# A change to a kernel

A Trainium2 kernel in raw Bass for eight cores. Each change is traced through the code before it is run; then its result is given, and at the end why.

## The inputs

From the reference program:

~~~python
kernel_name = 'mk_conv_preact_d4_conv_nhwc256_r4_4f69e1'
~~~

The reference program's inputs, by name, type and shape, before any split over the cores:

~~~text
x: float32 [2, 64, 64, 64]
L0_conv_kernel: float32 [3, 3, 2, 32, 64]
L0_conv_bias: float32 [64]
L1_conv_W: float32 [64, 64]
L2_conv_W: float32 [64, 64]
L3_conv_W_in: float32 [256, 64]
L3_conv_conv_w: float32 [128, 1, 4]
L3_conv_conv_b: float32 [128]
L3_conv_W_out: float32 [64, 128]
~~~

## The kernel

This version passes the check below. Parts that the changes do not touch are left out, as marked.

~~~python
from contextlib import ExitStack
import concourse.bass as bass
from concourse import mybir
F32 = mybir.dt.float32
F16 = mybir.dt.float16
U32 = mybir.dt.uint32
ALU = mybir.AluOpType
ACT = mybir.ActivationFunctionType
CORES = 8
B, IMG, C = 2, 64, 64
SHARES = CORES // B
T = IMG * IMG
HALVES = 2
HC = HALVES * C
HT = T // HALVES
HROWS = IMG // HALVES
QT = T // SHARES
SEAMS = SHARES
CTX = C // 2
LAYERS = 2
BANK = 512
CHUNKS = HT // BANK
TILES = T // 128
HTILES = HT // 128
DI = 128
TAPS = 4
GN_EPS = 1e-5
SIM_EPS = 1e-12
XN_SCALE = 256.0
P_SCALE = 2.0 ** 14
RELU_SCALE = P_SCALE ** 0.5 / XN_SCALE ** 2
T_SCALE = 16.0
EXPONENT = 0x7F800000
STEP_TILES = 4
GROUPS = T // BANK
PCOLS = STEP_TILES * BANK
COLUMNS = 2
QUAD = 32
QUADS = 128 // QUAD
def blocks_in_order():
    order = []
    for g in range(0, GROUPS, COLUMNS):
        own = range(g, g + COLUMNS)
        inner = [(a, q) for a in own for q in own if q <= a]
        if g:
            inner.sort(key=lambda block: block[0] == block[1])
            order += inner + [(a, q) for a in range(g + COLUMNS, GROUPS) for q in own]
        else:
            order += [(a, q) for q in own for a in range(q, CHUNKS)]
            order += [(a, q) for a in range(CHUNKS, GROUPS) for q in own]
    return order
BLOCKS = blocks_in_order()
STEPS = len(BLOCKS)
QUARTERED = [step for step, (a, g) in enumerate(BLOCKS) if a == g and COLUMNS <= g < GROUPS - COLUMNS]
TURNED = [step for step, (a, g) in enumerate(BLOCKS) if a != g or step in QUARTERED]
HALF_BANK = BANK // 2
HALF_TILES = STEP_TILES // 2
QUARTER = HALF_TILES * HALF_BANK
QUARTERED_COLS = PCOLS - QUARTER
AHEAD, MORE_AHEAD = 2, 3
TURN_LAG = 2
R_SLOTS, P_SLOTS, Q_SLOTS, TURN_SLOTS = 3, 4, 3, 4
PAIRS = (0, 2)
Y_BANKS, Z_BANKS = (4, 5), (6, 7)
PARTIALS = [(g, a) for g in range(0, GROUPS, COLUMNS) for a in range(g + COLUMNS, GROUPS)]
def is_turned(step):
    return step in TURNED
def columns_of(step, tile):
    return HALF_BANK if step in QUARTERED and tile < HALF_TILES else BANK
def tiles_of(weights, step, e):
    if step not in QUARTERED:
        return weights[:, e * 2 * BANK:(e + 1) * 2 * BANK].rearrange("p (z c n) -> p z c n", z=HALF_TILES, c=2)
    if e == 0:
        return weights[:, 0:QUARTER].rearrange("p (z c n) -> p z c n", z=HALF_TILES, c=1)
    return weights[:, QUARTER:QUARTERED_COLS].rearrange("p (c z n) -> p z c n", z=HALF_TILES, c=2)
def made_cols(step):
    return slice(0, QUARTERED_COLS if step in QUARTERED else PCOLS)
def turned_before(step):
    return sum(k < step for k in TURNED)
def similar_until(step):
    return min(step + AHEAD + (step >= MORE_AHEAD), STEPS - 1) + 1
def squared_by_dve(step):
    return step == 0
def steps_done(kind, layer, step, others=False):
    return sum((kind(i) != others) * (layer + (i <= step)) for i in range(STEPS))
def partial_of(step):
    a, g = BLOCKS[step]
    first = g - g % COLUMNS
    return PARTIALS.index((first, a)) if a >= first + COLUMNS else None
def sum_order():
    order = []
    for step in range(STEPS + TURN_LAG):
        if is_turned(step - TURN_LAG):
            a, g = BLOCKS[step - TURN_LAG]
            n = partial_of(step - TURN_LAG)
            order.append(("turned", step - TURN_LAG, ("y", a) if n is None else ("z", n)))
        if step < STEPS:
            order.append(("direct", step, ("y", BLOCKS[step][1])))
    return order
SUMS = sum_order()
FIRST_SUM = {to: (kind, step) for kind, step, to in reversed(SUMS)}
LAST_SUM = {to: (kind, step) for kind, step, to in SUMS}
EMPTIED = [[] for _ in range(STEPS)]
for kind, step, to in SUMS:
    if LAST_SUM[to] == (kind, step):
        EMPTIED[min(step + (TURN_LAG if kind == "turned" else 0) + 1, STEPS - 1)].append(to)
def group_of(to):
    return PARTIALS[to[1]][1] if to[0] == "z" else to[1]
LAST_TO = ("y", GROUPS - 1)
LAST_BANKS = (Y_BANKS[(GROUPS - 1) % len(Y_BANKS)], PAIRS[0])
LAST_ADDED = {group_of(to): to for added in EMPTIED for to in added}
FIRST_KEYS = {a: step for step, (a, g) in reversed(list(enumerate(BLOCKS)))}
FIRST_QUERIES = {g: step for step, (a, g) in reversed(list(enumerate(BLOCKS)))}
NORMED = (3, 2, 0, 1)
VALUES_ORDER = (3, 2, 0, 1)
SQUARED_BY_ACT = (slice(0, BANK), slice(BANK, 2 * BANK), slice(2 * BANK, 2 * BANK + BANK // 2))
SQUARED_BY_DVE = (slice(3 * BANK, HT), slice(2 * BANK + BANK // 2, 3 * BANK))
LOW_AHEAD_OF_POOL = 2
SPREAD_PLACES = ((4, 0), (0, 0), (4, 1), (4, 2))
SPREAD_TOGETHER = (2, 3)
def spread_place(i, tile):
    first, at = SPREAD_PLACES[i]
    return first + tile, slice(at * 128, (at + 1) * 128)
VBATCH = 4
VALUE_BATCHES = HTILES // VBATCH
ROWS = BANK // IMG
LEAD = TAPS
STRIP_ROWS = HROWS + 2
TAP_ROWS = {0: 0, 2: CTX, 1: 2 * CTX}
CENTRE_ROW = 3 * CTX
NORM_PACK = 4
LAST_ROW = (HTILES // NORM_PACK - 1) * HALVES
CONST_WIDTHS = (128, HC, 128, LAST_ROW + 32, SEAMS)
START_WARM = 13
STRIPS_SHARED = 2
PLACED_WIDTHS = (3 * C, LAYERS * HC, 1)
WARM_PRODUCTS = ((0, 8), (10, 3), (6, 8), (10, 12))
OWN = 4
PIECE = QT // OWN
def half_of(h):
    return slice(h * C, (h + 1) * C)
def chunk(n):
    return slice(n * BANK, (n + 1) * BANK)
SHARED_COLS = [chunk(n) for n in range(CHUNKS - 1)] + [
    slice(HT - BANK, HT - BANK // 2), slice(HT - BANK // 2, HT)]
WITHIN_HALVES = (slice(0, BANK // 2), slice(BANK // 2, BANK))
SPARE_BANK = 5
def conv_bank(n, within):
    return SPARE_BANK if n == CHUNKS - 1 and within.start >= BANK // 2 else n
def own_piece(n):
    return slice(n * PIECE, (n + 1) * PIECE)
def strip_part(n):
    return 0 if n == 0 else n * ROWS + 2, (n + 1) * ROWS + 2
STRIP_INNER = slice(1, IMG - 1)
STRIP_EDGES = (
# ... lines 156 to 159 left out
class Chain:
    def __init__(self, eng, sem):
        self.eng, self.sem, self.n = eng, sem, 0
    def link(self, ins):
        self.n += 1
        ins.then_inc(self.sem, 1)
        self.eng.wait_ge(self.sem, self.n)
def build(nc, x, x_strips, constants, placed_weights, w_in, dw_w, dw_b, w_out, out):
    with ExitStack() as ctx:
        def sb(name, shape, dt=F32):
            return ctx.enter_context(nc.sbuf_tensor(name, shape, dt))
        def sem(name):
            return ctx.enter_context(nc.semaphore(name))
        X = sb("X", [HC, HT])
        Xn = sb("Xn", [HC, HT])
        Hn, Hsq = sb("Hn", [HC, HT]), sb("Hsq", [HC, HT])
        XS = sb("XS", [128, T], F16)
        XR = sb("XR", [128, T], F16)
        consts = sb("consts", [128, sum(CONST_WIDTHS)])
        starts = [sum(CONST_WIDTHS[:i]) for i in range(len(CONST_WIDTHS))]
        ident, quad_mean, strip_mean, tile_rows, mask = (
            consts[:, a:a + n] for a, n in zip(starts, CONST_WIDTHS))
# ... lines 182 to 184 left out
        w_diag = placed[:, 3 * C:3 * C + LAYERS * HC].rearrange("p (l n) -> p l n", n=HC)
        conv_bias = placed[:, 3 * C + LAYERS * HC:]
        conv_seam = sb("conv_seam", [128, 2, SEAMS, C])
        w_sq = sb("w_sq", [HC, LAYERS, HC])
        w_pow = sb("w_pow", [HC, LAYERS, HC])
        w_scaled = sb("w_scaled", [HC, LAYERS, HC])
        y_unscale = sb("y_unscale", [HC, LAYERS])
# ... lines 192 to 210 left out
        dev2 = sb("dev2", [HC, 1])
        eps, unread = sb("eps", [HC, 1]), sb("unread", [HC, 1])
        gvar = sb("gvar", [HC, 1])
        gstd = sb("gstd", [HC, 1])
        rstd0 = sb("rstd0", [HC, 1])
        newton = sb("newton", [HC, 1])
        rhalf = sb("rhalf", [HC, 1])
# ... lines 218 to 221 left out
        n2, nrm, nrt, inv = (sb(n, [128, 128]) for n in ("n2", "nrm", "nrt", "inv"))
        TW = sb("TW", [128, HALVES, HTILES, C])
# ... lines 224 to 232 left out
        before = sb("before", [HC, TAPS - 1])
# ... lines 234 to 236 left out
        Yg = [Hsq[:, own_piece(n)] for n in range(OWN)]
        PS = ctx.enter_context(nc.psum_tensor("PS", [128, 8, BANK], F32))
        def value_sums(v):
            return PS[:, v, :].rearrange("p (k h d) -> p h k d", h=HALVES, d=C)
        consts_loaded, placed_loaded, ssm_w_loaded = (
            sem(n) for n in ("consts_loaded", "placed_loaded", "ssm_w_loaded"))
        x_loaded = [sem(f"x_loaded{n}") for n in range(CHUNKS)]
# ... lines 244 to 246 left out
        dve_step = sem("dve_step")
        wsq_ready, wnorm_ready, wstd_in, wstd_ready, wscaled_ready = (
            sem(n) for n in ("wsq_ready", "wnorm_ready", "wstd_in", "wstd_ready", "wscaled_ready"))
        wgate_ready, gate_lo_ready = sem("wgate_ready"), sem("gate_lo_ready")
        wtaps_ready, wtapsT_ready, w_last_ready = sem("wtaps_ready"), sem("wtapsT_ready"), sem("w_last_ready")
        stats_ready, gmean_ready, dev2_ready, gvar_ready, std_ready, norm_ready = (
            sem(n) for n in ("stats_ready", "gmean_ready", "dev2_ready", "gvar_ready", "std_ready", "norm_ready"))
        strip_dve_ready, strip_act_ready, conv_ready, x_updated = (
            sem(n) for n in ("strip_dve_ready", "strip_act_ready", "conv_ready", "x_updated"))
        h_ready, hsq_ready, hsq_dve_ready, n2_ready, n2max_ready, nrm_ready, inv_ready = (
            sem(n) for n in ("h_ready", "hsq_ready", "hsq_dve_ready", "n2_ready", "n2max_ready", "nrm_ready", "inv_ready"))
        bc_ready, xn_ready = sem("bc_ready"), sem("xn_ready")
        hi_ready = [sem(f"hi{h}_ready") for h in range(HALVES)]
        lo_ready = [sem(f"lo{h}_ready") for h in range(HALVES)]
        first_hi_crossed, first_lo_crossed = sem("first_hi_crossed"), sem("first_lo_crossed")
        keys_moved = [sem(f"keys{i}_moved") for i in range(CHUNKS)]
        queries_moved = [None] + [sem(f"queries{i}_moved") for i in range(1, GROUPS)]
        t_ready, tw_ready = sem("t_ready"), sem("tw_ready")
# ... lines 265 to 269 left out
        def wait_squared(eng, layer, step):
            if squared_by_dve(step):
                eng.wait_ge(whole_ready, steps_done(squared_by_dve, layer, step))
            else:
                eng.wait_ge(sq_done, steps_done(squared_by_dve, layer, step, others=True))
        def nth_turned(layer, step):
            return layer * len(TURNED) + turned_before(step)
        def wait_turned(eng, n):
            eng.wait_ge(turned[n % TURN_SLOTS], 16 * QUADS * (n // TURN_SLOTS + 1))
        def wait_weights_used(eng, layer, step):
            if is_turned(step):
                eng.wait_ge(quads_turned, nth_turned(layer, step) + 1)
            eng.wait_ge(pv_done, layer * STEPS + step + 1)
        def wait_summed(eng, layer, to):
            kind, step = LAST_SUM[to]
            if kind == "turned":
                eng.wait_ge(turned_used, nth_turned(layer, step) + 1)
            else:
                eng.wait_ge(pv_done, layer * STEPS + step + 1)
# ... lines 289 to 295 left out
        def _(sp):
# ... lines 297 to 308 left out
            for layer in range(LAYERS):
# ... lines 310 to 314 left out
                for i in range(CHUNKS):
                    cols = chunk(CHUNKS + i)
                    sp.wait_ge(hi_ready[1], layer * CHUNKS + i + 1)
                    sp.dma_start(XS[0:C, cols], XR[C:HC, cols]).then_inc(keys_moved[i], 16)
                    sp.wait_ge(lo_ready[1], layer * CHUNKS + i + 1)
                    sp.dma_start(XR[0:C, cols], XS[C:HC, cols]).then_inc(queries_moved[CHUNKS + i], 16)
                for step in TURNED:
                    n = nth_turned(layer, step)
# ... lines 323 to 336 left out
        def _(pool):
# ... lines 338 to 347 left out
            for side, ky in enumerate((0, 2)):
                for k in range(SEAMS):
                    nc.gpsimd.tensor_tensor(conv_seam[:, side, k, :], conv_w[:, ky, :],
                                            mask[:, k:k + 1].to_broadcast([128, C]), ALU.mult).then_inc(seam_w_ready, 1)
            nc.gpsimd.tensor_tensor(w_sq[:], w_diag, w_diag, ALU.mult).then_inc(wsq_ready, 1)
            rows = half_of(1)
            for layer in range(LAYERS):
                pool.wait_ge(lo_ready[0], layer * CHUNKS + LOW_AHEAD_OF_POOL)
                for i in range(CHUNKS):
                    cols, at = chunk(i), chunk(CHUNKS + i)
                    pool.wait_ge(xn_ready, layer * CHUNKS + i + 1)
                    one = ones[rows, 0:1].to_broadcast([C, BANK])
                    nc.gpsimd.tensor_tensor(XR[rows, at], Xn[rows, cols], one, ALU.mult).then_inc(hi_ready[1], 1)
                    pool.wait_ge(hi_ready[1], layer * CHUNKS + i + 1)
                    nc.gpsimd.tensor_tensor(XS[rows, at], Xn[rows, cols], XR[rows, at], ALU.subtract).then_inc(
                        lo_ready[1], 1)
            other = half_of(1)
# ... lines 365 to 373 left out
        def _(act):
            def group_std(done):
                act.wait_ge(gmean_ready, done)
                nc.scalar.activation(dev2[:], PS[:, 6, 0:1], ACT.Square, bias=mv[:, 0:1], scale=-1.0).then_inc(dev2_ready, 1)
                act.wait_ge(gvar_ready, done)
                nc.scalar.activation(gstd[:], PS[:, 4, 0:1], ACT.Sqrt, bias=eps[:]).then_inc(std_ready, 1)
            act.wait_ge(eps_ready, 1)
            nc.scalar.activation(unread[:], eps[:], ACT.Sqrt)
            group_std(1)
            act.wait_ge(norm_ready, 1)
            for n in range(CHUNKS):
# ... lines 385 to 388 left out
                    ins = nc.scalar.activation(part, part, ACT.Identity, bias=nshift[:], scale=rstd[:])
                ins.then_inc(strip_act_ready, 1)
            act.wait_ge(wstd_in, 1)
            nc.scalar.activation(w_pow[:], w_pow[:], ACT.Sqrt).then_inc(wstd_ready, 1)
            for layer in range(LAYERS):
                if layer == 1:
                    act.wait_ge(wtapsT_ready, 1)
# ... lines 396 to 402 left out
                for cols in SQUARED_BY_ACT:
                    nc.scalar.activation(Hsq[:, cols], X[:, cols], ACT.Square, bias=nshift[:],
                                         scale=rstd[:]).then_inc(hsq_ready, 1)
                for n, v in enumerate(VALUES_ORDER):
                    if n == 1:
                        act.wait_ge(n2max_ready, layer + 1)
                        nc.scalar.activation(nrm[:], n2[:], ACT.Sqrt).then_inc(nrm_ready, 1)
                    act.wait_ge(t_ready, layer * VALUE_BATCHES + n + 1)
                    nc.scalar.activation(TW[:, :, v * VBATCH:(v + 1) * VBATCH, :], value_sums(v), ACT.Copy).then_inc(
                        tw_ready, 1)
                def high_part(i):
                    act.wait_ge(xn_ready, layer * CHUNKS + i + 1)
                    cols = chunk(i)
                    nc.scalar.activation(XS[0:C, cols], Xn[0:C, cols], ACT.Copy).then_inc(hi_ready[0], 1)
                    if i == 0:
                        nc.scalar.activation(XR[C:HC, cols], Xn[0:C, cols], ACT.Copy).then_inc(first_hi_crossed, 1)
                def relu(step, parts=range(2)):
                    at = layer * STEPS + step
                    if at >= R_SLOTS:
                        wait_squared(act, *divmod(at - R_SLOTS, STEPS))
                    for e in parts:
                        bank = PAIRS[(at * 2 + e) % len(PAIRS)]
                        act.wait_ge(s_ready, at * 2 + e + 1)
                        cols = columns_of(step, e * HALF_TILES)
                        nc.scalar.activation(tiles_of(Rr[at % R_SLOTS], step, e),
                                             PS[:, bank:bank + 2, 0:cols].rearrange("p z (c n) -> p z c n", n=HALF_BANK),
                                             ACT.Relu, scale=RELU_SCALE).then_inc(relu_done, 1)
                def square(step):
                    at = layer * STEPS + step
                    act.wait_ge(relu_done, at * 2 + 2)
                    if at >= P_SLOTS:
                        wait_weights_used(act, *divmod(at - P_SLOTS, STEPS))
                    cols = made_cols(step)
                    nc.scalar.activation(Pp[at % P_SLOTS][:, cols], Rr[at % R_SLOTS][:, cols], ACT.Square).then_inc(sq_done, 1)
                for i in range(CHUNKS - 1):
                    high_part(i)
                relu(0, [0])
                high_part(CHUNKS - 1)
                relu(0, [1])
                for step in range(STEPS):
                    if step + 1 < STEPS:
# ... lines 444 to 450 left out
            for n in range(OWN):
                nc.scalar.activation(seq[C:2 * C, LEAD + n * PIECE:LEAD + (n + 1) * PIECE], X[own, own_piece(n)],
                                     ACT.Identity, bias=nshift[own, :], scale=rstd[own, :]).then_inc(seq_second_ready, 1)
            for n in range(OWN):
                act.wait_ge(uz_ready, n + 1)
# ... lines 456 to 459 left out
        def _(dve):
            link = Chain(dve, dve_step).link
            nc.vector.memset(eps[:], GN_EPS).then_inc(eps_ready, 1)
            for n in range(CHUNKS):
                dve.wait_ge(x_loaded[n], 16)
                ins = nc.vector.bn_stats(bn[:, n, :], X[:, chunk(n)])
            link(ins)
            def group_norm(done, mean_column=0, entries=len(SHARED_COLS)):
                nc.vector.bn_aggr(mv[:], bn[:, 0:entries, :].rearrange("p n s -> p (n s)")).then_inc(stats_ready, 1)
                dve.wait_ge(dev2_ready, done)
                nc.vector.tensor_copy(gmean[:], PS[:, 6, mean_column:mean_column + 1])
                dve.wait_ge(std_ready, done)
                nc.vector.reciprocal(rstd0[:], gstd[:])
                link(nc.vector.tensor_scalar(gvar[:], PS[:, 4, 0:1], GN_EPS, None, ALU.add))
                nc.vector.scalar_tensor_tensor(out=newton[:], in0=rstd0[:], scalar=rstd0[:, 0:1], in1=gvar[:],
                                               op0=ALU.mult, op1=ALU.mult)
                nc.vector.tensor_scalar(rhalf[:], rstd0[:], -0.5, None, ALU.mult)
# ... lines 477 to 480 left out
                nc.vector.scalar_tensor_tensor(out=nshift[:], in0=newton[:], scalar=-3.0, in1=mhalf[:],
                                               op0=ALU.add, op1=ALU.mult).then_inc(norm_ready, 1)
            def normalised(out_, in_, rows):
                return nc.vector.tensor_scalar(out_, in_, gmean[rows, 0:1], rstd[rows, 0:1], ALU.subtract, ALU.mult)
            def normalise_strips(n):
                dve.wait_ge(strip_loaded[n], 16)
                first, end = strip_part(n)
                if n < STRIPS_SHARED:
                    part = strip[0][:, first:end, STRIP_INNER]
                    normalised(part, part, slice(0, HC))
                for rows, edge in STRIP_EDGES:
                    part = strips[rows, :, first:end, edge]
                    ins = normalised(part, part, rows)
                ins.then_inc(strip_dve_ready, 1)
            def add_conv(n, cols):
                within = slice(cols.start - n * BANK, cols.stop - n * BANK)
                nc.vector.scalar_tensor_tensor(out=X[:, cols], in0=PS[:, conv_bank(n, within), within],
                                               scalar=conv_bias, in1=X[:, cols], op0=ALU.add,
                                               op1=ALU.add).then_inc(x_updated, 1)
            def scale_value_weights():
                flat = "p l n -> p (l n)"
                dve.wait_ge(wnorm_ready, 1)
                nc.vector.tensor_scalar(w_pow[:].rearrange(flat), PS[:, 4, 0:LAYERS * HC], 1e-30, None,
                                        ALU.max).then_inc(wstd_in, 1)
                dve.wait_ge(wstd_ready, 1)
                bits = w_pow[:].rearrange(flat).bitcast(U32)
                link(nc.vector.tensor_scalar(bits, bits, EXPONENT, None, ALU.bitwise_and))
                mirrored = w_sq[:].rearrange(flat).bitcast(U32)
                link(nc.vector.tensor_scalar(mirrored, bits, EXPONENT, None, ALU.bitwise_xor))
                nc.vector.scalar_tensor_tensor(out=w_scaled[:], in0=w_diag, scalar=T_SCALE / 2, in1=w_sq[:],
                                               op0=ALU.mult, op1=ALU.mult).then_inc(wscaled_ready, 1)
            def output_scales():
                dve.wait_ge(wscaled_ready, 1)
                for l in range(LAYERS):
                    ins = nc.vector.scalar_tensor_tensor(out=w_sq[:, l, :], in0=w_pow[:, l, :],
                                                         scalar=1.0 / (T_SCALE * P_SCALE), in1=ident,
                                                         op0=ALU.mult, op1=ALU.mult)
                link(ins)
                link(nc.vector.tensor_reduce(out=y_unscale[:], in_=w_sq[:], axis=mybir.AxisListType.X, op=ALU.add))
            def last_weights():
                dve.wait_ge(ssm_w_loaded, 16 * 4)
                for i in range(TAPS):
                    ins = nc.vector.tensor_scalar(w_taps_nat[:, i, :], w_in_nat[:, 0, :], dw[:, TAPS - 1 - i:TAPS - i], None,
                                                  ALU.mult)
                ins.then_inc(wtaps_ready, 1)
                gate = w_in_nat[:, 1, :]
                link(nc.vector.scalar_tensor_tensor(out=gate_abs[:], in0=gate, scalar=-1.0, in1=gate, op0=ALU.mult,
                                                    op1=ALU.max))
                link(nc.vector.tensor_reduce(out=gate_max[:], in_=gate_abs[:], axis=mybir.AxisListType.X, op=ALU.max))
                link(nc.vector.tensor_scalar(gate_pow[:], gate_max[:], 1e-30, None, ALU.max))
                bits = gate_pow[:].bitcast(U32)
                link(nc.vector.tensor_scalar(bits, bits, EXPONENT, None, ALU.bitwise_and))
                link(nc.vector.reciprocal(gate_inv[:], gate_pow[:]))
                nc.vector.tensor_scalar(gate_unscale[:], gate_pow[:], 1.0 / (T_SCALE * XN_SCALE), None, ALU.mult)
                nc.vector.tensor_scalar(gate_nat[:], gate, gate_inv[:, 0:1], T_SCALE, ALU.mult, ALU.mult).then_inc(
                    wgate_ready, 1)
            def split_gate():
                dve.wait_ge(w_last_ready, 1)
                for half in (half_of(0), half_of(1)):
                    nc.vector.tensor_tensor(gate_lo[half, :], gate_t[:], gate_hi[0:C, :], ALU.subtract).then_inc(
                        gate_lo_ready, 1)
# ... lines 542 to 555 left out
            for layer in range(LAYERS):
                group_norm(layer + 2)
                dve.wait_ge(norm_ready, layer + 2)
                for n, i in enumerate(NORMED):
                    if n == CHUNKS - 1:
                        dve.wait_ge(n2_ready, layer + 1)
                        nc.vector.tensor_scalar(n2[:], PS[:, 7, 0:128], SIM_EPS, None, ALU.max).then_inc(n2max_ready, 1)
                    normalised(Hn[:, chunk(i)], X[:, chunk(i)], slice(0, HC)).then_inc(h_ready, 1)
                    if n < len(SQUARED_BY_DVE):
                        cols = SQUARED_BY_DVE[n]
                        dve.wait_ge(h_ready, layer * len(NORMED) + n + 1)
                        nc.vector.tensor_tensor(Hsq[:, cols], Hn[:, cols], Hn[:, cols], ALU.mult).then_inc(hsq_dve_ready, 1)
                dve.wait_ge(nrm_ready, layer + 1)
                link(nc.vector.reciprocal(nrm[:], nrm[:]))
                link(nc.vector.scalar_tensor_tensor(out=nrt[:], in0=nrm[:], scalar=-0.5 * XN_SCALE, in1=nrm[:],
                                                    op0=ALU.mult, op1=ALU.mult))
                link(nc.vector.tensor_tensor(nrt[:], nrt[:], n2[:], ALU.mult))
                nc.vector.scalar_tensor_tensor(out=inv[:], in0=nrt[:], scalar=1.5 * XN_SCALE, in1=nrm[:],
                                               op0=ALU.add, op1=ALU.mult).then_inc(inv_ready, 1)
                def unit_vectors(i):
                    dve.wait_ge(bc_ready, layer * CHUNKS + i + 1)
                    (bank, cols), (last, _) = spread_place(i, 0), spread_place(i, STEP_TILES - 1)
                    Xn_i, Hn_i = (of[:, chunk(i)].rearrange("p (k n) -> p k n", n=128) for of in (Xn, Hn))
                    nc.vector.tensor_tensor(Xn_i, PS[:, bank:last + 1, cols], Hn_i, ALU.mult).then_inc(xn_ready, 1)
                def low_part(i):
                    rows, cols = half_of(0), chunk(i)
                    dve.wait_ge(hi_ready[0], layer * CHUNKS + i + 1)
                    nc.vector.tensor_tensor(XS[C:HC, cols], Xn[rows, cols], XS[rows, cols], ALU.subtract).then_inc(
                        lo_ready[0], 1)
                    if i == 0:
                        dve.wait_ge(lo_ready[0], layer * CHUNKS + 1)
                        nc.vector.tensor_copy(XR[rows, cols], XS[C:HC, cols]).then_inc(first_lo_crossed, 1)
                unit_vectors(0)
                unit_vectors(1)
                for i in range(CHUNKS):
                    low_part(i)
                    if i + 2 < CHUNKS:
                        unit_vectors(i + 2)
                def turn_quads(step):
                    at, n = layer * STEPS + step, nth_turned(layer, step)
                    wait_squared(dve, layer, step)
                    if n >= Q_SLOTS:
                        wait_turned(dve, n - Q_SLOTS)
                    tiles, first = (HALF_TILES, QUARTER) if step in QUARTERED else (STEP_TILES, 0)
                    squares = tiles * tiles * 128
                    nc.vector.transpose(
                        Pq[n % Q_SLOTS][:, 0:squares].rearrange("p (b j k r) -> p k j b r", b=QUADS, j=tiles, k=tiles),
                        Pp[at % P_SLOTS][:, first:first + squares].rearrange("p (k j r b) -> p k j b r", k=tiles, j=tiles,
                                                                             b=QUADS)
                    ).then_inc(quads_turned, 1)
                def whole_square(step):
                    at = layer * STEPS + step
                    dve.wait_ge(relu_done, at * 2 + 2)
                    if at >= P_SLOTS:
                        wait_weights_used(dve, *divmod(at - P_SLOTS, STEPS))
                    cols = made_cols(step)
                    relu = Rr[at % R_SLOTS][:, cols]
                    nc.vector.tensor_tensor(Pp[at % P_SLOTS][:, cols], relu, relu, ALU.mult).then_inc(whole_ready, 1)
                def add_to_image(group, bank, freed, part, within=slice(0, BANK)):
                    nonlocal added
                    first = group % CHUNKS * BANK
# ... lines 617 to 626 left out
                def add_sums(group):
                    wait_summed(dve, layer, ("y", group))
                    for part in range(2):
                        add_to_image(group, Y_BANKS[group % len(Y_BANKS)], y_used, part)
                def add_partial(n):
                    wait_summed(dve, layer, ("z", n))
                    for part in range(2):
                        add_to_image(PARTIALS[n][1], Z_BANKS[n % len(Z_BANKS)], z_used, part)
                def statistics(n):
                    return nc.vector.bn_stats(bn[:, n, :], X[:, SHARED_COLS[n]])
                def add_last_halves():
                    for n, within in enumerate(WITHIN_HALVES):
                        if n == 0:
                            dve.wait_ge(last_half_summed, layer + 1)
                        else:
                            dve.wait_ge(turned_used, (layer + 1) * len(TURNED))
                        for part in range(2):
                            add_to_image(GROUPS - 1, LAST_BANKS[n], y_used if n else None, part, within)
                        dve.wait_ge(x_added, added)
                        ins = statistics(CHUNKS - 1 + n)
                    return ins
# ... lines 648 to 684 left out
            def into_image(n):
                dve.wait_ge(o_ready, n + 1)
                nc.vector.tensor_tensor(X[own, own_piece(n)], PS[0:C, 4 + n, 0:PIECE], X[own, own_piece(n)],
                                        ALU.add).then_inc(x_final, 1)
# ... lines 689 to 696 left out
        def _(pe):
            mm = nc.tensor.matmul
            def keep_warm(products):
                for _ in range(products):
                    mm(PS[:, 7, 0:128], ones[:], ones[:], start=True, stop=True)
            def group_means(done, means=quad_mean):
                keep_warm(WARM_PRODUCTS[done - 1][0])
                pe.wait_ge(stats_ready, done)
                ins = mm(PS[:, 6, 0:1], quad_mean, mv[:, 0:1], start=True, stop=True)
                if means is not quad_mean:
                    ins = mm(PS[:, 6, 1:2], means, mv[:, 0:1], start=True, stop=True)
                ins.then_inc(gmean_ready, 1)
                mm(PS[:, 4, 0:1], means, mv[:, 1:2], start=True, stop=False)
                pe.wait_ge(dev2_ready, done)
                mm(PS[:, 4, 0:1], means, dev2[:], start=False, stop=True).then_inc(gvar_ready, 1)
                keep_warm(WARM_PRODUCTS[done - 1][1])
            pe.wait_ge(ones_ready, 1)
# ... lines 714 to 717 left out
            for n in range(CHUNKS):
# ... lines 719 to 724 left out
                def operand(h, ky, cols):
                    first = n * ROWS + ky + cols.start // IMG
                    return strip[h][:, first:first + (cols.stop - cols.start) // IMG, :].rearrange("p r w -> p (r w)")
                def taps(h, ky, cols, weights, start=False, stop=False):
                    return mm(PS[half_of(h), conv_bank(n, cols), cols], weights, operand(h, ky, cols), start=start, stop=stop)
                for cols in [slice(0, BANK)] if n < CHUNKS - 1 else WITHIN_HALVES:
# ... lines 731 to 744 left out
                if n == 0:
                    pe.wait_ge(wsq_ready, 1)
                    mm(PS[:, 4, 0:LAYERS * HC], ones[:], w_sq[:].rearrange("p l n -> p (l n)"), start=True,
                       stop=True).then_inc(wnorm_ready, 1)
            def transpose_last_weights():
                pe.wait_ge(wtaps_ready, 1)
                for s in range(2):
                    nc.tensor.transpose(PS[:, 3, s * DI:(s + 1) * DI],
                                        w_taps_nat[:, 2 * s:2 * s + 2, :].rearrange("d t c -> d (t c)"), ident)
                pe.wait_ge(wgate_ready, 1)
                nc.tensor.transpose(PS[0:C, 3, 2 * DI:3 * DI], gate_nat[:], ident)
                nc.tensor.transpose(PS[:, 3, 3 * DI:3 * DI + C], w_out_nat[:], ident[0:C, 0:C]).then_inc(
                    wtapsT_ready, 1)
            for layer in range(LAYERS):
# ... lines 759 to 761 left out
                def values(v):
                    for i in range(VBATCH):
                        k = v * VBATCH + i
                        ins = mm(PS[:, v, i * HC:(i + 1) * HC],
                                 Hn[:, k * 128:(k + 1) * 128], w_scaled[:, layer, :], start=True, stop=True)
                    ins.then_inc(t_ready, 1)
                def spread(i):
                    for k in range(STEP_TILES):
                        bank, cols = spread_place(i, k)
                        rows = slice(k * 32, (k + 1) * 32)
                        ins = mm(PS[:, bank, cols], row_of[rows, i * STEP_TILES + k, :], inv[rows, :], start=True, stop=True)
                    return ins
# ... lines 774 to 777 left out
                def wait_normed(v):
                    pe.wait_ge(h_ready, layer * len(NORMED) + NORMED.index(v) + 1)
                def squared_norms(cols, start=False, stop=False):
                    for k in range(cols.start // 128, cols.stop // 128):
                        at = LAST_ROW - k // NORM_PACK * HALVES
                        rows = slice(k % NORM_PACK * 32, (k % NORM_PACK + 1) * 32)
                        ins = mm(PS[rows, 7, 0:128], tile_rows[:, at:at + 32], Hsq[:, k * 128:(k + 1) * 128],
                                 start=start, stop=stop)
                    return ins
# ... lines 787 to 791 left out
                for n in range(2):
                    pe.wait_ge(hsq_ready, layer * len(SQUARED_BY_ACT) + n + 1)
                    squared_norms(SQUARED_BY_ACT[n], start=(n == 0))
                pe.wait_ge(hsq_dve_ready, layer * len(SQUARED_BY_DVE) + 1)
                squared_norms(SQUARED_BY_DVE[0])
                pe.wait_ge(hsq_ready, (layer + 1) * len(SQUARED_BY_ACT))
                squared_norms(SQUARED_BY_ACT[2], stop=True)
                pe.wait_ge(hsq_dve_ready, (layer + 1) * len(SQUARED_BY_DVE))
                squared_norms(SQUARED_BY_DVE[1], stop=True).then_inc(n2_ready, 1)
                for v in other_values:
                    wait_normed(v)
                    values(v)
                pe.wait_ge(inv_ready, layer + 1)
                spread(0).then_inc(bc_ready, 1)
                pe.wait_ge(tw_ready, (layer + 1) * VALUE_BATCHES)
                spread(1).then_inc(bc_ready, 1)
                pe.wait_ge(xn_ready, layer * CHUNKS + 1)
                for i in SPREAD_TOGETHER:
                    ins = spread(i)
                ins.then_inc(bc_ready, len(SPREAD_TOGETHER))
                def similarities(step):
                    a, g = BLOCKS[step]
                    at = layer * STEPS + step
                    if step == FIRST_KEYS[a]:
                        half, i = divmod(a, CHUNKS)
                        pe.wait_ge(lo_ready[half], layer * CHUNKS + i + 1)
                        if half == 1:
                            pe.wait_ge(keys_moved[i], (layer + 1) * 16)
                    if step == FIRST_QUERIES[g]:
                        if g == 0:
                            pe.wait_ge(first_hi_crossed, layer + 1)
                            pe.wait_ge(first_lo_crossed, layer + 1)
                        else:
                            pe.wait_ge(queries_moved[g], (layer + 1) * (32 if g < CHUNKS else 16))
                    for jj in range(STEP_TILES):
                        pair = at * 2 + jj // 2
                        bank = PAIRS[pair % len(PAIRS)] + jj % 2
                        if jj % 2 == 0 and step * 2 + jj // 2 >= len(PAIRS):
                            pe.wait_ge(relu_done, pair - len(PAIRS) + 1)
                        j = a * STEP_TILES + jj
                        keys, cols = XS[:, j * 128:(j + 1) * 128], columns_of(step, jj)
                        queries = slice(g * BANK, g * BANK + cols)
                        mm(PS[:, bank, 0:cols], keys, XS[:, queries], start=True, stop=False)
                        ins = mm(PS[:, bank, 0:cols], keys, XR[:, queries], start=False, stop=True)
                        if jj % 2 == 1:
                            ins.then_inc(s_ready, 1)
                def values_of(group, tile):
                    return divmod(group * STEP_TILES + tile, HTILES)
                def wait_bank(kind, step, to):
                    if FIRST_SUM[to] != (kind, step):
                        return
                    if to[0] == "z":
                        n = layer * len(PARTIALS) + to[1]
                        if n >= len(Z_BANKS):
                            pe.wait_ge(z_used, n - len(Z_BANKS) + 1)
                    else:
                        n = layer * GROUPS + to[1]
                        if n >= len(Y_BANKS):
                            pe.wait_ge(y_used, n - len(Y_BANKS) + 1)
                def weighted_sums(step):
                    a, g = BLOCKS[step]
# ... lines 853 to 918 left out
            def out_product(n):
                pe.wait_ge(gated_ready, n + 1)
                mm(PS[0:C, 4 + n, 0:PIECE], w_outT[:], Yg[n], start=True, stop=True).then_inc(o_ready, 1)
# ... lines 922 to 935 left out
_WEIGHTS = ['L3_conv_W_in', 'L3_conv_conv_w', 'L3_conv_conv_b', 'L3_conv_W_out']
def kernel(**inputs):
# ... lines 938 to 961 left out
    bias = _np.concatenate([conv_b] * HALVES)[:, None]
    placed = _np.concatenate([taps.reshape(128, -1), diagonal.reshape(HC, -1), bias], axis=1).astype(x.dtype)
    cores = []
    for core in range(CORES):
# ... lines 966 to 982 left out
    args = [nc.dram_tensor(name, a.shape, _mybir.dt.from_np(a.dtype), kind="ExternalInput").ap()
            for name, a in cores[0].items()]
    args.append(nc.dram_tensor("out_0_dram", (C, QT), _mybir.dt.float32, kind="ExternalOutput").ap())
# ... lines 986 to 990 left out
~~~

## The check

Each version is built for the chip and then run in the instruction-level simulator with its race detector on. The run must end, and the outputs must be finite and agree with the reference within bounds. A version can fail by a data race, a semaphore race, a deadlock, NaN or inf, wrong values, a read of memory that it has not written, or a refusal by the build. The simulator fills memory that was never written with NaN and refuses most reads of bytes that still belong to an earlier tile.

## Change 1, to the kernel above

~~~diff
--- before.py
+++ after.py
@@ -116,11 +116,10 @@
 SQUARED_BY_ACT = (slice(0, BANK), slice(BANK, 2 * BANK), slice(2 * BANK, 2 * BANK + BANK // 2))
 SQUARED_BY_DVE = (slice(3 * BANK, HT), slice(2 * BANK + BANK // 2, 3 * BANK))
 LOW_AHEAD_OF_POOL = 2
-SPREAD_PLACES = ((4, 0), (0, 0), (4, 1), (4, 2))
-SPREAD_TOGETHER = (2, 3)
+SPREAD_BANK = 4
+VALUES_BEHIND_SPREAD = 1
 def spread_place(i, tile):
-    first, at = SPREAD_PLACES[i]
-    return first + tile, slice(at * 128, (at + 1) * 128)
+    return SPREAD_BANK + tile, slice(i * 128, (i + 1) * 128)
 VBATCH = 4
 VALUE_BATCHES = HTILES // VBATCH
 ROWS = BANK // IMG
@@ -211,7 +210,6 @@
         dev2 = sb("dev2", [HC, 1])
         eps, unread = sb("eps", [HC, 1]), sb("unread", [HC, 1])
         gvar = sb("gvar", [HC, 1])
-        gstd = sb("gstd", [HC, 1])
         rstd0 = sb("rstd0", [HC, 1])
         newton = sb("newton", [HC, 1])
         rhalf = sb("rhalf", [HC, 1])
@@ -237,7 +235,7 @@
         Yg = [Hsq[:, own_piece(n)] for n in range(OWN)]
         PS = ctx.enter_context(nc.psum_tensor("PS", [128, 8, BANK], F32))
         def value_sums(v):
-            return PS[:, v, :].rearrange("p (k h d) -> p h k d", h=HALVES, d=C)
+            return PS[:, VALUES_ORDER.index(v), :].rearrange("p (k h d) -> p h k d", h=HALVES, d=C)
         consts_loaded, placed_loaded, ssm_w_loaded = (
             sem(n) for n in ("consts_loaded", "placed_loaded", "ssm_w_loaded"))
         x_loaded = [sem(f"x_loaded{n}") for n in range(CHUNKS)]
@@ -376,9 +374,9 @@
                 act.wait_ge(gmean_ready, done)
                 nc.scalar.activation(dev2[:], PS[:, 6, 0:1], ACT.Square, bias=mv[:, 0:1], scale=-1.0).then_inc(dev2_ready, 1)
                 act.wait_ge(gvar_ready, done)
-                nc.scalar.activation(gstd[:], PS[:, 4, 0:1], ACT.Sqrt, bias=eps[:]).then_inc(std_ready, 1)
+                nc.scalar.activation(rstd0[:], PS[:, 4, 0:1], ACT.Abs_reciprocal_sqrt, bias=eps[:]).then_inc(std_ready, 1)
             act.wait_ge(eps_ready, 1)
-            nc.scalar.activation(unread[:], eps[:], ACT.Sqrt)
+            nc.scalar.activation(unread[:], eps[:], ACT.Abs_reciprocal_sqrt)
             group_std(1)
             act.wait_ge(norm_ready, 1)
             for n in range(CHUNKS):
@@ -389,7 +387,7 @@
                     ins = nc.scalar.activation(part, part, ACT.Identity, bias=nshift[:], scale=rstd[:])
                 ins.then_inc(strip_act_ready, 1)
             act.wait_ge(wstd_in, 1)
-            nc.scalar.activation(w_pow[:], w_pow[:], ACT.Sqrt).then_inc(wstd_ready, 1)
+            nc.scalar.activation(w_pow[:], w_pow[:], ACT.Abs_reciprocal_sqrt).then_inc(wstd_ready, 1)
             for layer in range(LAYERS):
                 if layer == 1:
                     act.wait_ge(wtapsT_ready, 1)
@@ -403,13 +401,16 @@
                 for cols in SQUARED_BY_ACT:
                     nc.scalar.activation(Hsq[:, cols], X[:, cols], ACT.Square, bias=nshift[:],
                                          scale=rstd[:]).then_inc(hsq_ready, 1)
-                for n, v in enumerate(VALUES_ORDER):
+                def copy_values(n):
+                    v = VALUES_ORDER[n]
                     if n == 1:
                         act.wait_ge(n2max_ready, layer + 1)
-                        nc.scalar.activation(nrm[:], n2[:], ACT.Sqrt).then_inc(nrm_ready, 1)
+                        nc.scalar.activation(nrm[:], n2[:], ACT.Abs_reciprocal_sqrt).then_inc(nrm_ready, 1)
                     act.wait_ge(t_ready, layer * VALUE_BATCHES + n + 1)
                     nc.scalar.activation(TW[:, :, v * VBATCH:(v + 1) * VBATCH, :], value_sums(v), ACT.Copy).then_inc(
                         tw_ready, 1)
+                for n in range(VALUE_BATCHES - VALUES_BEHIND_SPREAD):
+                    copy_values(n)
                 def high_part(i):
                     act.wait_ge(xn_ready, layer * CHUNKS + i + 1)
                     cols = chunk(i)
@@ -434,10 +435,13 @@
                         wait_weights_used(act, *divmod(at - P_SLOTS, STEPS))
                     cols = made_cols(step)
                     nc.scalar.activation(Pp[at % P_SLOTS][:, cols], Rr[at % R_SLOTS][:, cols], ACT.Square).then_inc(sq_done, 1)
-                for i in range(CHUNKS - 1):
-                    high_part(i)
+                high_part(0)
+                for n in range(VALUE_BATCHES - VALUES_BEHIND_SPREAD, VALUE_BATCHES):
+                    copy_values(n)
+                high_part(1)
                 relu(0, [0])
-                high_part(CHUNKS - 1)
+                high_part(2)
+                high_part(3)
                 relu(0, [1])
                 for step in range(STEPS):
                     if step + 1 < STEPS:
@@ -468,9 +472,9 @@
                 nc.vector.bn_aggr(mv[:], bn[:, 0:entries, :].rearrange("p n s -> p (n s)")).then_inc(stats_ready, 1)
                 dve.wait_ge(dev2_ready, done)
                 nc.vector.tensor_copy(gmean[:], PS[:, 6, mean_column:mean_column + 1])
+                dve.wait_ge(gvar_ready, done)
+                link(nc.vector.tensor_scalar(gvar[:], PS[:, 4, 0:1], GN_EPS, None, ALU.add))
                 dve.wait_ge(std_ready, done)
-                nc.vector.reciprocal(rstd0[:], gstd[:])
-                link(nc.vector.tensor_scalar(gvar[:], PS[:, 4, 0:1], GN_EPS, None, ALU.add))
                 nc.vector.scalar_tensor_tensor(out=newton[:], in0=rstd0[:], scalar=rstd0[:, 0:1], in1=gvar[:],
                                                op0=ALU.mult, op1=ALU.mult)
                 nc.vector.tensor_scalar(rhalf[:], rstd0[:], -0.5, None, ALU.mult)
@@ -507,16 +511,16 @@
                 link(nc.vector.tensor_scalar(bits, bits, EXPONENT, None, ALU.bitwise_and))
                 mirrored = w_sq[:].rearrange(flat).bitcast(U32)
                 link(nc.vector.tensor_scalar(mirrored, bits, EXPONENT, None, ALU.bitwise_xor))
-                nc.vector.scalar_tensor_tensor(out=w_scaled[:], in0=w_diag, scalar=T_SCALE / 2, in1=w_sq[:],
+                nc.vector.scalar_tensor_tensor(out=w_scaled[:], in0=w_diag, scalar=T_SCALE * 2, in1=w_pow[:],
                                                op0=ALU.mult, op1=ALU.mult).then_inc(wscaled_ready, 1)
             def output_scales():
                 dve.wait_ge(wscaled_ready, 1)
                 for l in range(LAYERS):
-                    ins = nc.vector.scalar_tensor_tensor(out=w_sq[:, l, :], in0=w_pow[:, l, :],
-                                                         scalar=1.0 / (T_SCALE * P_SCALE), in1=ident,
+                    ins = nc.vector.scalar_tensor_tensor(out=w_pow[:, l, :], in0=w_sq[:, l, :],
+                                                         scalar=1.0 / (4 * T_SCALE * P_SCALE), in1=ident,
                                                          op0=ALU.mult, op1=ALU.mult)
                 link(ins)
-                link(nc.vector.tensor_reduce(out=y_unscale[:], in_=w_sq[:], axis=mybir.AxisListType.X, op=ALU.add))
+                link(nc.vector.tensor_reduce(out=y_unscale[:], in_=w_pow[:], axis=mybir.AxisListType.X, op=ALU.add))
             def last_weights():
                 dve.wait_ge(ssm_w_loaded, 16 * 4)
                 for i in range(TAPS):
@@ -566,7 +570,6 @@
                         dve.wait_ge(h_ready, layer * len(NORMED) + n + 1)
                         nc.vector.tensor_tensor(Hsq[:, cols], Hn[:, cols], Hn[:, cols], ALU.mult).then_inc(hsq_dve_ready, 1)
                 dve.wait_ge(nrm_ready, layer + 1)
-                link(nc.vector.reciprocal(nrm[:], nrm[:]))
                 link(nc.vector.scalar_tensor_tensor(out=nrt[:], in0=nrm[:], scalar=-0.5 * XN_SCALE, in1=nrm[:],
                                                     op0=ALU.mult, op1=ALU.mult))
                 link(nc.vector.tensor_tensor(nrt[:], nrt[:], n2[:], ALU.mult))
@@ -585,12 +588,9 @@
                     if i == 0:
                         dve.wait_ge(lo_ready[0], layer * CHUNKS + 1)
                         nc.vector.tensor_copy(XR[rows, cols], XS[C:HC, cols]).then_inc(first_lo_crossed, 1)
-                unit_vectors(0)
-                unit_vectors(1)
                 for i in range(CHUNKS):
+                    unit_vectors(i)
                     low_part(i)
-                    if i + 2 < CHUNKS:
-                        unit_vectors(i + 2)
                 def turn_quads(step):
                     at, n = layer * STEPS + step, nth_turned(layer, step)
                     wait_squared(dve, layer, step)
@@ -762,7 +762,7 @@
                 def values(v):
                     for i in range(VBATCH):
                         k = v * VBATCH + i
-                        ins = mm(PS[:, v, i * HC:(i + 1) * HC],
+                        ins = mm(PS[:, VALUES_ORDER.index(v), i * HC:(i + 1) * HC],
                                  Hn[:, k * 128:(k + 1) * 128], w_scaled[:, layer, :], start=True, stop=True)
                     ins.then_inc(t_ready, 1)
                 def spread(i):
@@ -798,17 +798,18 @@
                 squared_norms(SQUARED_BY_ACT[2], stop=True)
                 pe.wait_ge(hsq_dve_ready, (layer + 1) * len(SQUARED_BY_DVE))
                 squared_norms(SQUARED_BY_DVE[1], stop=True).then_inc(n2_ready, 1)
-                for v in other_values:
+                for v in other_values[:-VALUES_BEHIND_SPREAD]:
                     wait_normed(v)
                     values(v)
                 pe.wait_ge(inv_ready, layer + 1)
                 spread(0).then_inc(bc_ready, 1)
-                pe.wait_ge(tw_ready, (layer + 1) * VALUE_BATCHES)
-                spread(1).then_inc(bc_ready, 1)
+                for v in other_values[-VALUES_BEHIND_SPREAD:]:
+                    wait_normed(v)
+                    values(v)
                 pe.wait_ge(xn_ready, layer * CHUNKS + 1)
-                for i in SPREAD_TOGETHER:
+                for i in range(1, CHUNKS):
                     ins = spread(i)
-                ins.then_inc(bc_ready, len(SPREAD_TOGETHER))
+                ins.then_inc(bc_ready, CHUNKS - 1)
                 def similarities(step):
                     a, g = BLOCKS[step]
                     at = layer * STEPS + step
@@ -817,21 +818,25 @@
                         pe.wait_ge(lo_ready[half], layer * CHUNKS + i + 1)
                         if half == 1:
                             pe.wait_ge(keys_moved[i], (layer + 1) * 16)
-                    if step == FIRST_QUERIES[g]:
-                        if g == 0:
-                            pe.wait_ge(first_hi_crossed, layer + 1)
-                            pe.wait_ge(first_lo_crossed, layer + 1)
-                        else:
-                            pe.wait_ge(queries_moved[g], (layer + 1) * (32 if g < CHUNKS else 16))
+                    if step == FIRST_QUERIES[g] and g:
+                        pe.wait_ge(queries_moved[g], (layer + 1) * (32 if g < CHUNKS else 16))
                     for jj in range(STEP_TILES):
                         pair = at * 2 + jj // 2
                         bank = PAIRS[pair % len(PAIRS)] + jj % 2
                         if jj % 2 == 0 and step * 2 + jj // 2 >= len(PAIRS):
                             pe.wait_ge(relu_done, pair - len(PAIRS) + 1)
+                        if step == 0 and jj % 2 == 0:
+                            pe.wait_ge(tw_ready, layer * VALUE_BATCHES + PAIRS[pair % len(PAIRS)] + 2)
                         j = a * STEP_TILES + jj
                         keys, cols = XS[:, j * 128:(j + 1) * 128], columns_of(step, jj)
                         queries = slice(g * BANK, g * BANK + cols)
                         mm(PS[:, bank, 0:cols], keys, XS[:, queries], start=True, stop=False)
+                        if step == 0 and jj == 0:
+                            continue
+                        if step == 0 and jj == 1:
+                            pe.wait_ge(first_hi_crossed, layer + 1)
+                            pe.wait_ge(first_lo_crossed, layer + 1)
+                            mm(PS[:, bank - 1, 0:cols], XS[:, (j - 1) * 128:j * 128], XR[:, queries], start=False, stop=True)
                         ins = mm(PS[:, bank, 0:cols], keys, XR[:, queries], start=False, stop=True)
                         if jj % 2 == 1:
                             ins.then_inc(s_ready, 1)
~~~

### Trace

1. The diff, in order.
- `spread_place`: every chunk i now goes to banks 4..7, columns i*128; earlier chunk 1 used banks 0..3.
- `gstd` removed. `value_sums` and `values` use bank `VALUES_ORDER.index(v)`: 3→0, 2→1, 0→2, 1→3.
- ACT: `Sqrt` becomes `Abs_reciprocal_sqrt` into `rstd0`, `unread`, `w_pow`, `nrm`. Value copies are split 3 + 1 around `high_part(0)`, and `relu(0, [0])` precedes `high_part(2)`.
- DVE: `gvar` is read from bank 4 after `gvar_ready`, not after `std_ready`. Two reciprocals go, the weight scales swap `w_sq`/`w_pow`, and unit and low parts alternate.
- PE: `values(1)` goes behind `spread(0)`; spreads 1..3 go together with `bc_ready` +3. `tw_ready` waits move into step 0, whose first two tiles interleave.

2. Is the weight scaling still right? `w_pow` becomes p = 2^(E-127), at most 1/norm. XOR with `EXPONENT` gives `w_sq` = 2^(128-E) = 2/p. `w_scaled` = w * 2T * p. The unscale is (2/p)/(4*T*P) = 1/(2pTP). The product is w/P, as required, and the size of `w_scaled` stays between T and 2T times w/norm. `output_scales` overwrites `w_pow` only after `dve.wait_ge(wscaled_ready, 1)`, so the read by `w_scaled` is finished.

3. Are the norms right? `nrm` now holds 1/sqrt(n2). `nrt` = -128*nrm²*n2 and `inv` = (nrt+384)*nrm = 256*nrm*(1.5-0.5*nrm²*n2), one Newton step. In `group_norm`, `newton` = rstd0²*gvar and `rhalf` = -0.5*rstd0, the same form. The Trainium skill names accuracy issues for `Rsqrt` and `Reciprocal`, not for this function; it does not say whether this enum member is accepted everywhere. The refinement covers a moderate error, and for `w_pow` any nearby power of two cancels.

4. Who writes `rstd0` before its readers? ACT does, with `std_ready`; `newton` and `rhalf` follow `dve.wait_ge(std_ready, done)`. For the next call, ACT waits `gmean_ready`, which follows the next `stats_ready`, after DVE has finished the former norm. Part of `group_norm` is left out, but the data dependence through `newton` to `nshift` is visible in outline. Closed.

5. Who reads bank 4 after `gvar_ready`? ACT: `act.wait_ge(gvar_ready, done)`, then `Abs_reciprocal_sqrt` on `PS[:, 4, 0:1]`. DVE: `dve.wait_ge(gvar_ready, done)`, then `tensor_scalar(gvar[:], PS[:, 4, 0:1], ...)`. With done = 1 both are released by the same PE increment. DVE's preceding waits are `dev2_ready`, met before that increment. ACT's `std_ready` is awaited only after DVE's read. Nothing puts one read behind the other, in either direction.
The Trainium skill's PSUM page says two engines on one bank and quadrant collide, reads against reads included, ScalarE read with VectorE read measured. All 128 partitions are read, so all four quadrants overlap. The replaced code read bank 4 from DVE after `std_ready`, which ordered the pair. Bank 6 still has that order: DVE's `gmean` copy waits `dev2_ready`, ACT's completion. This suspicion stays open as a bank conflict; it recurs at done = 2, 3 and 4.

6. Do the value banks collide with old contents? Layer 0: `values(3)` writes bank 0 after normalisation, which follows DVE's convolution adds and statistics. Layer 1: bank 3 holds the transposed last weights. `values(1)` reaches it only after `inv_ready`, hence after ACT's `nrm`, which is queued behind the ACT section that waits `wtapsT_ready`; the copying lines are left out. No fault shown.

7. Spread trips. `spread(0)` writes banks 4..7 after `inv_ready`, so the n2 read of bank 7 is complete. `spread(1)`..`spread(3)` follow `xn_ready` = 4*layer+1, so `unit_vectors(0)` has left those banks. `bc_ready` runs 1, then 4; DVE waits 2, 3 and 4, all met once the whole group has landed. Column 384..512 fits the bank. The first weighted sum into bank 4 needs the step 0 square, behind `relu(0,[1])`, behind `high_part(3)` and its `xn_ready` of 4. Closed by that chain.

8. Can ACT and PE deadlock? ACT copies n = 0, 1, 2 without needing a spread. PE issues `spread(0)` and `values(1)` without waiting for ACT's fourth copy. DVE makes unit 0; ACT makes `high_part(0)`, then copy 3; DVE makes low 0 and its crossing. PE pair 0 then raises `s_ready`, freeing `relu(0, [0])`. DVE can make unit 1 meanwhile, so `high_part(1)` does not block. Pool's wait for low count 2 is also met. No cycle.

9. Step 0 similarities, layer 0. Pair 0 waits `tw_ready` 2: copies of banks 0 and 1 done. Pair 1 waits 4: banks 2 and 3 done. In layer 1 the values are 6 and 8. The waits of 4 and 8 also stand before any use of the whole `TW` by the sums. Tile 0 opens bank 0 and `continue`s; tile 1 opens bank 1, waits both crossings, closes bank 0 with keys j-1, then closes bank 1. Separate banks keep their written-bits apart. `s_ready` sits on the last of four products, and matmuls complete in order. Tiles 2 and 3 are ordinary; later steps keep the old form. Values are right.

10. Weighing. The arithmetic, the spread banks and the step 0 split close. The remaining fault is step 5: two engines read PSUM bank 4 with no order between them, in the first group normalisation, early in the run and released by one increment. Whether the detector counts two reads as a bank conflict is the uncertainty; the chip's rule does. `Abs_reciprocal_sqrt` is a lesser risk. The forecast is a race on PSUM bank 4 between ACT and DVE.

Verdict before the run: it fails with a data race (chance of passing: 40 in 100).

### Result

The version failed with a data race.

~~~text
PsumBankConflict: PSUM bank conflict (core 0): Activation READ(PS) and the earlier DVE READ(PS) both use PSUM bank 4, partitions 0-31, and nothing orders them: the earlier instruction is DVE instruction #8 and engine Activation is only synchronized with DVE instructions through #6.
Prior Instruction I-1317 : DVE TensorScalarPtr wait:S[gvar_ready]>=1 out=[dt.float32@gvar_set:[[1, 128], [1, 1]]] in=[dt.float32@PS_set+2048:[[4096, 128], [1, 1]], 0.00001] op0=AluOpType.add reverse0=False op1=AluOpType.bypass reverse1=False apply_transpose=False is_tensor_scalar_addr=False is_scalar_tensor_tensor=False is_tensor_tensor_scan=False negate_second_output=False  update:S[dve_step]++1
Current Instruction I-579 : ACT Activation wait:S[gvar_ready]>=1 out=[dt.float32@rstd0_set:[[1, 128], [1, 1]]] in=[dt.float32@PS_set+2048:[[4096, 128], [1, 1]], dt.float32@eps_set:[[1, 128], [1, 1]], 1, 0] func=ActivationFunctionType.Abs_reciprocal_sqrt  update:S[std_ready]++1
~~~

## Trying a fix

Step 5 found it. I-1317 is DVE's `gvar` read and I-579 ACT's `rstd0` activation, both released by `gvar_ready` >= 1 on bank 4. Every group norm shares these lines. The repair must order the reads; waiting `std_ready` first does so without delaying ACT.

~~~diff
--- before.py
+++ after.py
@@ -473,7 +473,6 @@
                 dve.wait_ge(dev2_ready, done)
                 nc.vector.tensor_copy(gmean[:], PS[:, 6, mean_column:mean_column + 1])
-                dve.wait_ge(gvar_ready, done)
+                dve.wait_ge(std_ready, done)
                 link(nc.vector.tensor_scalar(gvar[:], PS[:, 4, 0:1], GN_EPS, None, ALU.add))
-                dve.wait_ge(std_ready, done)
                 nc.vector.scalar_tensor_tensor(out=newton[:], in0=rstd0[:], scalar=rstd0[:, 0:1], in1=gvar[:],
                                                op0=ALU.mult, op1=ALU.mult)
~~~

ACT raises `std_ready` when its bank 4 read completes, and it had waited for `gvar_ready`, so DVE's read follows both PE and ACT at every `done`. No count changes, and ACT waits on nothing new, so no cycle arises. `link` still finishes `gvar` before `newton`. The remaining risk is a fault hidden behind this early one, in the moved value banks or the accuracy of `Abs_reciprocal_sqrt`; the trace closes most of that. Chance of passing: 86 in 100.

The patched version passed the check.

The pass confirms that this ordering clears the report and that no second fault was hidden for the check; the patched version was not run on a chip. The patch cures the fault. It gives up only the overlap of DVE's `gvar` read with ACT's activation; the rest of the change stays. That it holds "at every `done`" rests on ACT's calls for done = 2, 3 and 4, which are in left-out lines.

## Why change 1 failed

The rule is on the Trainium skill's PSUM page: two engines must not touch one bank and quadrant unordered, two reads included. In the kernel before the change `dve.wait_ge(std_ready, done)` protected this read, because ACT increments `std_ready` on its own read.

A chip can be harmed: the page measured ScalarE-read against VectorE-read raising `PSUM_COLLISION`, with mostly wrong data for colliding reads. Those runs used back-to-back accesses; whether these single-column reads overlap on a chip was not run.

The trace in hindsight. The forecast was right. Step 5 decided it: it named bank 4, the two engines, the shared `gvar_ready` release and the lost `std_ready` order. The result settles step 10's doubt about "Whether the detector counts two reads as a bank conflict": it does. The pass of the patched version settles for the check, not for a chip, the doubt over `Abs_reciprocal_sqrt`, which that version keeps. Step 4 rested partly on left-out `group_norm` lines, step 6 on the left-out copy of the last weights, and step 5's recurrence at done = 2, 3 and 4 on left-out ACT calls.

To carry over. When a change moves a PSUM read to an earlier wait, check whether the old wait also kept another engine's access to that bank and quadrant apart; two engines' reads there, released by one semaphore count and ordered by nothing else, still conflict.
